# Graph attention layers, token ranking and feed-forward over four graphs

A Trainium2 kernel in raw Bass, and a series of changes to it. Each change is traced through the code, then its result is given.

The kernel handles four graphs of 1024 rows, with graph 0 and graph 3 written out and graphs 1 and 2 in a `Fori` loop. Each engine runs its own stream, with eight steps per graph on all but GpSimd, and counting semaphores such as `l0_acts`, `h_lo`, `l1_made`, `y_made` and `picked` are all that orders one stream against another. TensorE multiplies high and low halves of the operands into PSUM, ScalarE applies the activations, and VectorE forms the sums and low halves. Among the small rotating buffers are four `exp0` slots, two `relu0` slots and two `xa` slots. While graph `b` goes through its layers, the input tiles of graph `b + 1` are scanned in `xa`, and graph `b - 1` is ranked from `spread_ps`, PSUM banks 5 and 6. The chosen tokens then go through a feed-forward stage, and a second program, `build_full`, follows the lead program.

## The inputs

The reference program's inputs, by name, type and shape:

~~~text
x: float32 [4, 1024, 1024]
ctx_512: float32 [4, 1024, 256]
L0_xattn_W0: float32 [8, 256, 128]
L0_xattn_a_self0: float32 [8, 128]
L0_xattn_a_neigh0: float32 [8, 128]
L0_xattn_b0: float32 [8, 128]
L0_xattn_W1: float32 [8, 1024, 128]
L0_xattn_a_self1: float32 [8, 128]
L0_xattn_a_neigh1: float32 [8, 128]
L0_xattn_b1: float32 [8, 128]
L0_ffn_Wr: float32 [1024, 1]
L0_ffn_br: float32 [1]
L0_ffn_W1: float32 [1024, 4096]
L0_ffn_b1: float32 [4096]
L0_ffn_W2: float32 [4096, 1024]
L0_ffn_b2: float32 [1024]
~~~

## The kernel

This version passes the check below. Parts that the changes do not touch are left out, as marked.

~~~python
from contextlib import ExitStack
import concourse.bass as bass
from concourse import mybir
F32 = mybir.dt.float32
F32R = mybir.dt.float32r
I32 = mybir.dt.int32
U32 = mybir.dt.uint32
ALU = mybir.AluOpType
ACT = mybir.ActivationFunctionType
AX = mybir.AxisListType
P = 128
B, N, D = 4, 1024, 1024
FI = 256
H, FO = 8, 128
FF = 4096
TOP = N // 8
NT = N // P
KI = FI // P
KD = D // P
HALF = 512
NV = 5
GROUP = 256
GT = GROUP // P
CAP = N // 2
CT = CAP // P
NQ = CAP // GROUP
SLOTS = 2 * CT
GS = 2 * GT
NF = FF // P
FG = 4
MASK = -1.0e10
LRELU = 0.2
EPS = 1e-5
RSQRT_MAGIC = float(0x5F3759DF)
PARTS = [(0, 0), (0, 1), (1, 0)]
ROUNDINGS = 6.5e-7
UNDERFLOW = 200.0
LOOP_STEPS = 155
POOL_STEPS = 4
MASK_STEPS, FEAT_STEPS, HEAD_STEPS, ROW_STEPS, END_STEPS = 24, 8, 11, 8, 87
LAYER_STEPS = NT * FEAT_STEPS + H * (HEAD_STEPS + NT * ROW_STEPS)
class Names:
    pass
class Count:
    def __init__(self, sem):
        self.sem, self.base, self.n, self.loops = sem, 0, 0, []
    def inc(self, instruction):
        self.n += 1
        return instruction.then_inc(self.sem, 1)
    def value(self):
        return self.base + self.n
    def enter(self, i, first, each):
        self.loops.append((self.base, self.n, each))
        self.base, self.n = (i - first) * each + (self.base + self.n), 0
    def leave(self, turns):
        self.base, n, each = self.loops.pop()
        assert self.n == each, (self.n, each)
        self.n = n + turns * each
def rsqrt(dve, step, v, y, t):
    step(dve.tensor_scalar(y.bitcast(I32), v.bitcast(I32), -0.5, RSQRT_MAGIC, ALU.mult, ALU.add))
    for _ in range(4):
# ... lines 62 to 64 left out
        step(dve.tensor_tensor(y, y, t, ALU.mult))
def make_constants(sb, sem):
    k = Names()
    k.ident = sb("ident", [P, P])
    k.ones = sb("ones", [P, P])
    k.below = sb("below", [P, P])
    k.slot_i = sb("slot_i", [P, P], I32)
    k.slot = sb("slot", [P, P])
    k.row_i = sb("row_i", [P, NT], I32)
    k.row = sb("row", [P, NT])
    pool_made, dve_made = sem("pool_made"), sem("dve_made")
    def pool(e):
# ... lines 77 to 79 left out
        e.wait_ge(pool_made, 3)
        e.affine_select(out=k.ident[:], in_=k.ident[:], compare_op=ALU.is_equal, fill=0.0, base=0,
                        pattern=[[1, P]], channel_multiplier=-1).then_inc(pool_made, 1)
        e.affine_select(out=k.below[:], in_=k.below[:], compare_op=ALU.is_gt, fill=0.0, base=0,
                        pattern=[[-1, P]], channel_multiplier=1).then_inc(pool_made, 1)
        e.iota(k.slot_i[:], [[1, P]], base=0, channel_multiplier=0).then_inc(pool_made, 1)
        e.iota(k.row_i[:], [[P, NT]], base=0, channel_multiplier=1).then_inc(pool_made, 1)
    k.pool = pool
    def dve(e):
        e.wait_ge(pool_made, 7)
        e.tensor_copy(k.slot[:], k.slot_i[:]).then_inc(dve_made, 1)
        e.tensor_copy(k.row[:], k.row_i[:]).then_inc(dve_made, 1)
        e.wait_ge(dve_made, 2)
    k.dve = dve
    def pe(e):
        e.wait_ge(dve_made, 2)
    k.pe = pe
    return k
def make_ending(nc, sb, big, late, sem, k, a, out, feat_dram, ps):
    s = Names()
    s.index = sb("index", [P, NT], U32)
    s.row = sb("row_now", [P, NT])
    s.wr_sum = sb("wr_sum", [P, 1])
    s.br = sb("br", [P, 1])
    s.bn = sb("bn", [P, 2, 2, 6])
    s.stats = sb("stats", [P, NT, 2])
    s.dot = sb("dot", [P, NT])
    s.var = sb("var", [P, NT])
    s.rstd = sb("rstd", [P, NT])
    s.tmp = sb("tmp", [P, NT])
    s.scale = sb("scale", [P, NT])
    s.shift = sb("shift", [P, NT])
    s.values = sb("values", [P, NT, NV])
    s.ranks = sb("ranks", [P, NT, 3])
    s.rank = sb("rank", [P, NT])
    s.same = sb("same", [P, P])
    s.chosen = sb("chosen", [P, B * NV])
    s.token = sb("token", [P, B, 2], U32)
    s.weight = sb("weight", [P, B])
    with ExitStack() as place:
        s.w2s = [late(place, "fw2_hi", [P, FG, D], F32R), late(place, "fw2_lo", [P, FG, D], F32R)]
    s.x1 = big("x1", [P, NT, D])
    s.xin = big("xin", [P, 2, D])
    s.wr = big("wr", [P, D])
    s.diag = big("diag", [P, NT, P])
    spread_ps = ps[:, 5:7].rearrange("p a b -> p (a b)")
    s.products = spread_ps
    counted = s.diag[:].rearrange("p t c -> p (t c)")
    pick_ps = ps[:, 7, 0:NV]
    s.x_in = [sem("x_in0"), sem("x_in1")]
# ... lines 130 to 136 left out
    s.onehot_made = sem("onehot_made")
    s.picked = sem("picked")
    s.v = Count(sem("dve_step"))
    def done(ins):
        s.v.inc(ins)
        nc.vector.wait_ge(s.v.sem, s.v.value())
    s.done = done
    def sp_consts(e):
        e.dma_start(s.wr[:], a.wr.to_broadcast([P, D])).then_inc(s.consts_in, 16)
        e.dma_start(s.br[:], a.br.rearrange("(a o) -> a o", a=1).to_broadcast([P, 1])).then_inc(s.consts_in, 16)
    s.sp_consts = sp_consts
    def dve_consts(e):
        e.wait_ge(s.consts_in, 32)
        done(e.reduce_sum(s.wr_sum[:], s.wr[:], axis=AX.X))
        done(e.memset(s.ranks[:], 0.0))
        done(e.tensor_copy(s.row[:], k.row[:]))
    s.dve_consts = dve_consts
    def sp_tile(e, b, t, first=False):
        if not first:
            e.wait_ge(s.x1_made, b * NT + t - 1)
        e.dma_start(s.xin[:, t % 2], a.x[bass.ds((b * NT + t) * P, P), :]).then_inc(s.x_in[t % 2], 16)
    s.sp_tile = sp_tile
    def pool_gather(e, b, t):
        e.indirect_dma_start(out=s.x1[:, t].bitcast(U32), out_offset=None, in_=feat_dram,
                             in_offset=bass.IndirectOffsetOnAxis(ap=s.index[:, t:t + 1], axis=0),
                             ).then_inc(s.feat_in, 16)
    s.pool_gather = pool_gather
    def pool_add(e, b, t):
        e.wait_ge(s.x_in[t % 2], b * (NT // 2 * 16) + (t // 2 + 1) * 16)
        e.wait_ge(s.feat_in, (b * NT + NT) * 16)
        e.tensor_tensor(s.x1[:, t], s.x1[:, t], s.xin[:, t % 2], ALU.add).then_inc(s.x1_made, 1)
    s.pool_add = pool_add
    def dve_tile(e, b, t):
# ... lines 170 to 172 left out
        e.wait_ge(s.v.sem, s.v.value())
        s.v.inc(e.tensor_tensor_reduce(out=s.products, in0=s.x1[:, t], in1=s.wr[:], scale=1.0, scalar=0.0,
                                       op0=ALU.mult, op1=ALU.add, accum_out=s.dot[:, t:t + 1]))
        done(e.bn_aggr(s.stats[:, t], s.bn[:, t % 2].rearrange("p h s -> p (h s)")))
    s.dve_tile = dve_tile
# ... lines 178 to 197 left out
    def act_base(e, b, t):
        e.wait_ge(s.diag_made, b * NT + NT)
        e.activation(s.x1[:, t], s.x1[:, t], ACT.Identity, scale=s.scale[:, t:t + 1],
                     bias=s.shift[:, t:t + 1]).then_inc(s.base_made, 1)
    s.act_base = act_base
    def sp_base(e, b, t):
        e.wait_ge(s.base_made, b * NT + t + 1)
        e.dma_start(out[bass.ds((b * NT + t) * P, P), :], s.x1[:, t]).then_inc(s.base_out, 16)
    s.sp_base = sp_base
    def pe_spread(e, b):
        e.wait_ge(s.diag_made, b * NT + NT)
        for t in range(NT):
            ins = e.matmul(spread_ps[:, t * P:(t + 1) * P], k.ones[:], s.diag[:, t], start=True, stop=True)
        ins.then_inc(s.spread, 1)
    s.pe_spread = pe_spread
    def dve_rank(e, b, t):
        if t == 0:
            e.wait_ge(s.spread, b + 1)
        own, at = s.values[:, t, 1:2], t * P
        if t:
            s.v.inc(e.tensor_scalar(counted[:, 0:at], spread_ps[:, 0:at], own, 0.0, ALU.is_ge, ALU.add,
                                    accum_out=s.ranks[:, t, 0:1]))
        s.v.inc(e.tensor_scalar(counted[:, at:], spread_ps[:, at:], own, 0.0, ALU.is_gt, ALU.add,
                                accum_out=s.ranks[:, t, 1:2]))
        done(e.scalar_tensor_tensor(out=s.same[:], in0=spread_ps[:, at:at + P], scalar=own, in1=k.below[:],
                                    op0=ALU.is_equal, op1=ALU.mult, accum_out=s.ranks[:, t, 2:3]))
    s.dve_rank = dve_rank
    def dve_onehot(e, b):
        done(e.reduce_sum(s.rank[:], s.ranks[:], axis=AX.X))
        for t in range(NT):
            e.tensor_scalar(s.diag[:, t], k.slot[:], s.rank[:, t:t + 1], None,
                            ALU.is_equal).then_inc(s.onehot_made, 1)
    s.dve_onehot = dve_onehot
    def pe_pick(e, b):
        e.wait_ge(s.onehot_made, b * NT + NT)
        for t in range(NT):
            ins = e.matmul(pick_ps, s.diag[:, t], s.values[:, t], start=(t == 0), stop=(t == NT - 1))
        ins.then_inc(s.picked, 1)
    s.pe_pick = pe_pick
    def dve_chosen(e, b):
        e.wait_ge(s.picked, b + 1)
        done(e.tensor_copy(s.chosen[:, bass.ds(b * NV, NV)], pick_ps))
    s.dve_chosen = dve_chosen
    return s
def make_ffn(nc, big, sem, k, s, a, out, feat_dram, ps):
    f = Names()
    NTOK = B * TOP
    NO = 2 * B
    NGRP = NF // FG
# ... lines 247 to 272 left out
    def groups(e, turn):
        turn(0, True)
        with e.Fori(1, NGRP) as i:
            turn(i, False)
    def sp_biases(e):
        with nc.allow_non_contiguous_dma(reason="the bias by partition, 16 KB"):
            e.dma_start(b1[:], a.fb1.rearrange("(c p) -> p c", p=P)).then_inc(bias_in, 16)
        e.dma_start(b2[:], a.fb2.rearrange("(a d) -> a d", a=1).to_broadcast([P, D])).then_inc(bias_in, 16)
# ... lines 281 to 327 left out
    def w1_low(e, c, j, first):
        e.wait_ge(w1_hi, c + 1)
        if not first:
            e.wait_ge(up_made, c - 1)
        e.tensor_tensor(w1s[1][:, j % 2], w1[:, j], w1s[0][:, j % 2].bitcast(F32), ALU.subtract).then_inc(w1_lo, 1)
    def dve(e):
# ... lines 334 to 356 left out
        def w2_low(c, j, i, first):
            e.wait_ge(w2_hi, c + 1)
            if not first:
                e.wait_ge(down_made, i * NO)
            e.tensor_tensor(w2s[1][:, j], w2[:, j], w2s[0][:, j].bitcast(F32), ALU.subtract).then_inc(w2_lo, 1)
        def turn(i, first=False, last=False):
            for j in range(FG):
                c = i * FG + j
# ... lines 365 to 391 left out
    def act(e):
        def w1_high(i, j, first=False):
            e.wait_ge(w1_in[j], (i + 1) * 16)
            if not first:
                e.wait_ge(up_made, i * FG + j - 1)
            e.activation(w1s[0][:, j % 2], w1[:, j], ACT.Copy).then_inc(w1_hi, 1)
# ... lines 398 to 404 left out
        e.wait_ge(wl_soft, 1)
        e.activation(wl[:], ps[:, 4, 0:P], ACT.Exp, bias=soft[:, 1:2], accum_out=soft[:, 2:3]).then_inc(wl_exp, 1)
        e.wait_ge(bias_in, 32)
        e.wait_ge(s.base_out, B * NT * 16)
        def turn(i, first=False, last=False):
            for j in range(FG):
                c = i * FG + j
# ... lines 412 to 417 left out
                e.wait_ge(up_made, c + 1)
                if not (first and j < 2):
                    e.wait_ge(hid_lo, c - 1)
                e.activation(hid[:, j % 2], ps[:, j % 2], ACT.Gelu, bias=b1c(i, j)).then_inc(gelu, 1)
                e.wait_ge(gelu, c + 1)
                e.activation(hids[0][:, j], hid[:, j % 2], ACT.Copy).then_inc(hid_hi, 1)
            if not last:
                for j in range(2):
                    w1_high(i + 1, j)
        def b1c(i, j):
            return b1[:, i * FG + j:i * FG + j + 1] if isinstance(i, int) else b1[:, bass.ds(i * FG + j, 1)]
        turn(0, first=True)
        with e.Fori(1, NGRP - 1) as i:
            turn(i)
        turn(NGRP - 1, last=True)
    f.act = act
    def pe(e):
# ... lines 435 to 447 left out
        def turn(i, first):
            for j in range(FG):
                c = i * FG + j
                e.wait_ge(w1_lo, c + 1)
                if not (first and j < 2):
                    e.wait_ge(gelu, c - 1)
                for kk in range(KD):
                    for n, (w, x) in enumerate(PARTS):
                        ins = e.matmul(ps[:, j % 2], w1s[w][:, j % 2, kk], fxT[x][:, kk],
                                       start=(kk == 0 and n == 0), stop=(kk == KD - 1 and n == 2))
                ins.then_inc(up_made, 1)
            for o in range(NO):
                b, h = o // 2, o % 2
                if not (first and o < 2):
                    e.wait_ge(added, i * NO + o - 1)
                for j in range(FG):
                    if o == 0:
                        e.wait_ge(w2_lo, i * FG + j + 1)
                        e.wait_ge(hid_lo, i * FG + j + 1)
                    for n, (w, x) in enumerate(PARTS):
                        ins = e.matmul(ps[:, 2 + o % 2], hids[w][:, j, b * P:(b + 1) * P],
                                       w2s[x][:, j, h * HALF:(h + 1) * HALF],
                                       start=(j == 0 and n == 0), stop=(j == FG - 1 and n == 2))
                ins.then_inc(down_made, 1)
        groups(e, turn)
    f.pe = pe
    return f
def build_lead(nc, a, out, rows_dram, argmax_dram, place_dram, flag):
    LEAD_AT = {S: (2 * S, 2 * S + 1) for S in range(NT // 2)}
    CHUNKS_G1 = {1: range(0, 3), 2: range(3, 6), 3: range(6, KD)}
    CHUNKS_NEXT_G0 = {6: range(KD)}
    ARGMAX_AT, LEADS_AT, ROWS_AT = 3, 4, 5
    TILE_AT = {4: range(0, 4), 5: range(4, NT)}
    LOAD_AT = {2 + i: (2 * i, 2 * i + 1) for i in range(NT // 2)}
    NORM_AT, RANK_AT = 6, 7
    BASE_AT = {6: range(0, 4), 7: range(4, NT)}
    Q_W0, Q_B0, Q_W1, Q_CTX, Q_A0, Q_A1, Q_LEAD = 0, 2, 3, 11, 12, 13, 14
    with ExitStack() as ctx:
        def sem(name):
            return ctx.enter_context(nc.semaphore(name))
        def maker(stack):
            return lambda name, shape, dt=F32: stack.enter_context(nc.sbuf_tensor(name, shape, dt))
        def late(stack, name, shape, dt):
            return stack.enter_context(nc.sbuf_tensor(name, shape, dt))
        ps = ctx.enter_context(nc.psum_tensor("ps", [P, 8, HALF], F32))
        small = maker(ctx)
        k = make_constants(small, sem)
        b0 = small("b0", [P, H])
        att_sq = small("att_sq", [P, FO])
        bounds = small("bounds", [P, P])
        total = small("total", [P, 2])
        q = small("q", [P, 16])
        lead_sq = small("lead_sq", [P, NT])
        top = small("top", [P, NT, 8])
        top_at = small("top_at", [P, NT, 8], U32)
# ... lines 503 to 532 left out
        with ExitStack() as layers:
# ... lines 534 to 538 left out
            cx = big("cx", [P, CT, FI])
            cs = big("cs", [P, 2 * FI])
            cxT = [big("cxT_hi", [P, KI, GROUP], F32R), big("cxT_lo", [P, KI, GROUP], F32R)]
            hT = [big("hT_hi", [P, 2, KD, GROUP], F32R), big("hT_lo", [P, 2, KD, GROUP], F32R)]
# ... lines 543 to 568 left out
        def over_graphs(e, body):
            body(0, first=True)
            with e.Fori(1, B - 1) as b:
                body(b)
            body(B - 1, last=True)
        def pe_turn(e, b, gq, first=False):
            g = b * NQ + gq
            e.wait_ge(cx_in, (b + 1) * (CT * 16))
            if not first:
                e.wait_ge(cx_lo, g)
            for r in range(GT):
                for c in range(KI):
                    ins = e.transpose(ps[:, 4, (c * GT + r) * P:(c * GT + r + 1) * P],
                                      cx[:, gq * GT + r, c * P:(c + 1) * P], k.ident[:])
            ins.then_inc(cx_turned, 1)
        def act_turned(e, g, first=False):
            e.wait_ge(cx_turned, g + 1)
            if not first:
                e.wait_ge(l0_made, g * KD)
            e.activation(cxT[0][:], ps[:, 4].rearrange("p (c r) -> p c r", c=KI), ACT.Copy).then_inc(cx_hi, 1)
        def dve_turned(e, g):
            e.wait_ge(cx_hi, g + 1)
            e.tensor_tensor(cxT[1][:], ps[:, 4].rearrange("p (c r) -> p c r", c=KI),
                            cxT[0][:].bitcast(F32), ALU.subtract).then_inc(cx_lo, 1)
        def sp_square(e, n, first=False):
            if not first:
                e.wait_ge(cs_squared, n)
            e.dma_start(cs[:].rearrange("p (r f) -> p r f", r=2),
                        a.ctx[bass.ds(n * (2 * P), 2 * P), :].rearrange("(r p) f -> p r f", p=P)).then_inc(cs_in, 16)
        def act_square(e, n):
            e.wait_ge(cs_in, (n + 1) * 16)
            column = ctx_sq[:, n:n + 1] if isinstance(n, int) else ctx_sq[:, bass.ds(n, 1)]
            e.activation(cs[:], cs[:], ACT.Square, accum_out=column).then_inc(cs_squared, 1)
        def pe_layer0(e, g, c):
            n = g * KD + c
            if c == 0:
                e.wait_ge(cx_lo, g + 1)
            if not (isinstance(n, int) and n < 2):
                e.wait_ge(l0_acts, 2 * (n - 1))
            for kk in range(KI):
                for i, (w, x) in enumerate(PARTS):
                    ins = e.matmul(ps[:, c % 2, 0:GROUP], w0s[w][:, kk, c * P:(c + 1) * P], cxT[x][:, kk],
                                   start=(kk == 0 and i == 0), stop=(kk == KI - 1 and i == 2))
            ins.then_inc(l0_made, 1)
        def act_layer0(e, g, c):
            n = g * KD + c
            e.wait_ge(l0_made, n + 1)
            if not (isinstance(n, int) and n < 2):
                e.wait_ge(h_sum, n - 1)
            if not (isinstance(n, int) and n < 4):
                e.wait_ge(h_lo, n - 3)
            z = ps[:, c % 2, 0:GROUP]
            e.activation(relu0[:, c % 2], z, ACT.Relu, bias=b0[:, c:c + 1]).then_inc(l0_acts, 1)
            e.activation(exp0[:, c % 4], z, ACT.Exp, bias=b0[:, c:c + 1]).then_inc(l0_acts, 1)
        def dve_layer0(e, g, c, u):
            n = g * KD + c
            e.wait_ge(l0_acts, 2 * (n + 1))
            e.scalar_tensor_tensor(out=exp0[:, c % 4], in0=exp0[:, c % 4], scalar=1.0, in1=relu0[:, c % 2],
                                   op0=ALU.min, op1=ALU.add).then_inc(h_sum, 1)
        def act_high0(e, g, c, u):
            e.wait_ge(h_sum, g * KD + c + 1)
            if not (isinstance(g, int) and g < 2):
                e.wait_ge(l1_made, (g - 1) * GS)
            e.activation(hT[0][:, u, c], exp0[:, c % 4], ACT.Copy, bias=-1.0).then_inc(h_high, 1)
        def dve_low0(e, g, c, u):
            e.wait_ge(h_high, g * KD + c + 1)
            e.scalar_tensor_tensor(out=hT[1][:, u, c], in0=exp0[:, c % 4], scalar=-1.0,
                                   in1=hT[0][:, u, c].bitcast(F32), op0=ALU.add,
                                   op1=ALU.subtract).then_inc(h_lo, 1)
        def pe_layer1(e, b, S):
            g, r, h, u = b * NQ + S // GS, S // 2 % GT, S % 2, S // GS % 2
            n = b * SLOTS + S
            if S % GS == 0:
                e.wait_ge(h_lo, (g + 1) * KD)
            if not (isinstance(n, int) and n < 2):
                e.wait_ge(l1_acts, 2 * (n - 1))
            z = ps[:, 2 + h]
            cols = slice(h * HALF, (h + 1) * HALF)
            e.matmul(z, b1_rows[:], b1s[:, cols], start=True, stop=False)
            for kk in range(KD):
                for i, (w, x) in enumerate(PARTS):
                    ins = e.matmul(z, hT[w][:, u, kk, r * P:(r + 1) * P], w1s[x][:, kk, cols], start=False,
                                   stop=(kk == KD - 1 and i == 2))
            ins.then_inc(l1_made, 1)
        def act_layer1(e, b, S):
            n, h, r = b * SLOTS + S, S % 2, S // 2
            e.wait_ge(l1_made, n + 1)
            if not (isinstance(n, int) and n < 2):
                e.wait_ge(y_made, n - 1)
            e.activation(relu1[:, h], ps[:, 2 + h], ACT.Relu).then_inc(l1_acts, 1)
            if not (isinstance(b, int) and b * CT + r < 2):
                e.wait_ge(y_out[r % 2], b * (CT // 2 * 16) + r // 2 * 16)
            e.activation(y[:, r % 2, h * HALF:(h + 1) * HALF], ps[:, 2 + h], ACT.Exp).then_inc(l1_acts, 1)
        def dve_layer1(e, b, S):
            n, h, r = b * SLOTS + S, S % 2, S // 2
            e.wait_ge(l1_acts, 2 * (n + 1))
            yh = y[:, r % 2, h * HALF:(h + 1) * HALF]
            e.scalar_tensor_tensor(out=yh, in0=yh, scalar=1.0, in1=relu1[:, h], op0=ALU.min,
                                   op1=ALU.add).then_inc(y_made, 1)
        def sp_rows(e, b, r):
            e.wait_ge(y_made, b * SLOTS + 2 * r + 2)
            e.dma_start(rows_dram[bass.ds((b * CT + r) * P, P), :], y[:, r % 2].bitcast(U32)).then_inc(y_out[r % 2], 16)
        def sp_lead(e, n, first=False, par=0):
            if not first:
                e.wait_ge(xa_squared, n - 1)
                e.wait_ge(xa_read, n - 1)
            e.dma_start(xa[:, par], a.x[bass.ds(n * P, P), :]).then_inc(xa_in[par], 16)
        def dve_lead(e, b, t):
            e.wait_ge(xa_in[t % 2], b * (NT // 2 * 16) + (t // 2 + 1) * 16)
            x = xa[:, t % 2]
            v.inc(e.tensor_copy(l_first[:, t:t + 1], x[:, 0:1]))
            done(e.max(top[:, t], x))
            v.inc(e.tensor_tensor(l_gap[:, t:t + 1], top[:, t, 1:2], top[:, t, 0:1], ALU.subtract))
            e.max_index(top_at[:, t], top[:, t], x).then_inc(xa_read, 1)
        def act_squares(e, b, t):
            e.wait_ge(xa_in[t % 2], b * (NT // 2 * 16) + (t // 2 + 1) * 16)
            if not (isinstance(b, int) and b + t == 0):
                e.wait_ge(xa_squared, b * NT + t)
            e.activation(s.products, xa[:, t % 2], ACT.Square, accum_out=lead_sq[:, t:t + 1]).then_inc(xa_squared, 1)
        def dve_argmax(e, b, first=False):
            e.wait_ge(xa_read, b * NT + NT)
            if not first:
                e.wait_ge(argmax_out, b * 16)
                e.wait_ge(index_in, b * (NT * 16))
            v.inc(e.tensor_copy(argmax_own[:], top_at[:, :, 0]))
            done(e.tensor_copy(argmax_f[:], top_at[:, :, 0]))
            done(e.tensor_scalar(argmax_f[:], argmax_f[:], lead_row[:, 0:1], None, ALU.add))
            v.inc(e.tensor_scalar(lead_row[:], lead_row[:], float(N), None, ALU.add))
            e.tensor_copy(argmax[:], argmax_f[:]).then_inc(argmax_made, 1)
            e.wait_ge(v.sem, v.value())
        def dve_leads(e, b):
            e.wait_ge(xa_squared, b * NT + NT)
            e.wait_ge(v.sem, v.value())
            first_max = top[:, :, 0]
            done(e.tensor_scalar(l_var[:], lead_sq[:], 1.0 / D, EPS, ALU.mult, ALU.add))
            rsqrt(e, done, l_var[:], l_rstd[:], l_tmp[:])
            done(e.scalar_tensor_tensor(out=l_gap[:], in0=first_max, scalar=ROUNDINGS, in1=l_gap[:],
# ... lines 706 to 709 left out
        def sp_argmax(e, b):
            e.wait_ge(argmax_made, b + 1)
            with nc.allow_non_contiguous_dma(reason="4 KB of row numbers"):
                e.dma_start(argmax_dram[bass.ds(b * N, N), :].rearrange("(t p) o -> p (t o)", p=P),
                            argmax_own[:]).then_inc(argmax_out, 16)
        def pool_step(e, first=False):
            if not first:
                e.wait_ge(pool_steps.sem, pool_steps.value())
            pool_steps.inc(e.tensor_tensor(pool_mark[:], k.ones[:, 0:1], k.ones[:, 0:1], ALU.mult))
# ... lines 719 to 727 left out
        def split_7(e, x, to):
            v.inc(e.tensor_scalar(bits[:, 0], x, P - 1, None, ALU.bitwise_and))
            done(e.tensor_scalar(bits[:, 1], x, 7, None, ALU.logical_shift_right))
            done(e.tensor_copy(to, bits[:]))
        def dve_pairs(e, b, first=False):
# ... lines 733 to 739 left out
            for t in range(NT):
                e.tensor_scalar(s.diag[:, t], k.slot[:], parts[:, 0, t:t + 1], None, ALU.is_equal).then_inc(pairs_made, 1)
                e.tensor_scalar(upper[:, t], k.slot[:, 0:NT], parts[:, 1, t:t + 1], None,
                                ALU.is_equal).then_inc(pairs_made, 1)
        def pe_count(e, b):
            e.wait_ge(pairs_made, (b + 1) * (2 * NT))
# ... lines 746 to 748 left out
        def dve_present(e, b):
            e.wait_ge(pairs_counted, b + 1)
            e.tensor_scalar(present[:, 0:NT], count_ps, 1.0, None, ALU.min).then_inc(present_made, 1)
# ... lines 752 to 758 left out
        def dve_place(e, b, first=False):
# ... lines 760 to 773 left out
            for t in range(NT):
                e.tensor_scalar(s.diag[:, t], k.slot[:], parts[:, 0, t:t + 1], None, ALU.is_equal).then_inc(list_ready, 1)
                e.tensor_scalar(listed_rows[:, t], k.slot[:, 0:CT], parts[:, 1, t:t + 1], wanted[:, t:t + 1],
                                ALU.is_equal, ALU.mult).then_inc(list_ready, 1)
        def sp_places(e, b):
            e.wait_ge(table_made, b + 1)
            with nc.allow_non_contiguous_dma(reason="4 KB of places"):
                e.dma_start(place_dram[bass.ds(b * N, N), :].rearrange("(t p) o -> p (t o)", p=P),
                            place_out[:]).then_inc(table_out, 16)
# ... lines 783 to 809 left out
        def dve_move_index(e, b):
            e.wait_ge(slot_in, (b + 1) * (NT * 16))
            e.wait_ge(v.sem, v.value())
            e.tensor_copy(s.index[:], next_index[:]).then_inc(index_moved, 1)
# ... lines 814 to 841 left out
            def root(x):
                rsqrt(e, done, x, root_y, root_t)
                done(e.tensor_tensor(x, x, root_y, ALU.mult))
                done(e.tensor_scalar(x, x, 1.01, None, ALU.mult))
# ... lines 846 to 873 left out
        def _(e):
# ... lines 875 to 886 left out
                e.dma_start(w1_raw[:, c].rearrange("p (h o) -> p h o", h=H), a.w1[:, c]
                            ).then_inc(w_in[1 + c // (KD // 2)], 16)
                if c == 1:
                    sp_argmax(e, 0)
            s.sp_consts(e)
            sp_places(e, 0)
            def graph(b, first=False, last=False):
                for S in range(SLOTS):
                    if S in LEAD_AT and not last:
                        for t in LEAD_AT[S]:
                            sp_lead(e, (b + 1) * NT + t, par=t % 2)
                    if S == 0 and first:
                        e.wait_ge(w0_lo, KI)
                        for t in range(2):
                            s.sp_tile(e, 0, t, first=True)
                    if S < NT // 2:
                        sp_square(e, b * (NT // 2) + S, first=first and S == 0)
                    if S == NT // 2 and last:
                        e.wait_ge(cs_squared, B * NT // 2)
                        for i, src in enumerate((a.as0, a.an0, a.as1, a.an1)):
                            e.dma_start(att[i % 2 * H:(i % 2 + 1) * H, i // 2], src).then_inc(att_in, 16)
                    if S == ARGMAX_AT and not last:
                        sp_argmax(e, b + 1)
                    if S == ROWS_AT and not last:
                        sp_places(e, b + 1)
                    if not first:
                        for t in LOAD_AT.get(S, ()):
                            s.sp_tile(e, b - 1, t + 2)
                        for t in BASE_AT.get(S - 1, ()):
                            s.sp_base(e, b - 1, t)
                    if S % 2:
                        sp_rows(e, b, S // 2)
                if not first:
                    for t in BASE_AT[SLOTS - 1]:
                        s.sp_base(e, b - 1, t)
            over_graphs(e, graph)
            for t in range(2, NT):
                s.sp_tile(e, B - 1, t)
            for t in range(NT):
                s.sp_base(e, B - 1, t)
            f.sp(e)
        @block.gpsimd
        def _(e):
            def gather(b):
# ... lines 931 to 938 left out
                for t in range(NT):
                    s.pool_add(e, b, t)
            def graph(b, first=False, last=False):
                if not first:
                    gather(b - 1)
                if not last:
                    pool_twice(e, b + 1)
                    pool_rows(e, b + 1)
                if not first:
                    e.wait_ge(s.base_out, b * (NT * 16))
# ... lines 949 to 952 left out
            with e.Fori(1, B - 1) as b:
                pool_steps.enter(b, 1, POOL_STEPS)
                graph(b)
                pool_steps.leave(B - 2)
            graph(B - 1, last=True)
            gather(B - 1)
            f.pool(e)
        @block.vector
        def _(e):
# ... lines 962 to 984 left out
            def w1_low(c):
                e.wait_ge(w1_hi, c + 1)
                e.tensor_tensor(w1s[1][:, c], w1_raw[:, c], w1s[0][:, c].bitcast(F32), ALU.subtract).then_inc(w1_lo, 1)
# ... lines 988 to 991 left out
            dve_present(e, 0)
            w1_low(3)
            dve_place(e, 0, first=True)
            w1_low(4)
            dve_list(e, 0, first=True)
            for c in range(5, KD):
                w1_low(c)
            dve_turned(e, 0)
            for c in range(KD):
                dve_layer0(e, 0, c, 0)
                dve_low0(e, 0, c, 0)
            s.dve_consts(e)
            def chunks(g, cs, u):
                for c in cs:
                    dve_layer0(e, g, c, u)
                    if c > cs[0]:
                        dve_low0(e, g, c - 1, u)
                for c in cs[-1:]:
                    dve_low0(e, g, c, u)
            def graph(b, first=False, last=False):
                for S in range(SLOTS):
                    tiles = () if first else TILE_AT.get(S, ())
                    if S == 0:
                        dve_turned(e, b * NQ + 1)
                    chunks(b * NQ + 1, CHUNKS_G1.get(S, ()), 1)
                    if not last:
                        for t in LEAD_AT.get(S, ()):
                            dve_lead(e, b + 1, t)
                        if S == ARGMAX_AT:
                            dve_argmax(e, b + 1)
                        if S == LEADS_AT:
                            dve_leads(e, b + 1)
                        if S == ROWS_AT:
                            dve_pairs(e, b + 1)
                            if tiles:
                                s.dve_tile(e, b - 1, tiles[0])
                            dve_present(e, b + 1)
                            if tiles:
                                s.dve_tile(e, b - 1, tiles[1])
                            dve_place(e, b + 1)
                            if tiles:
                                s.dve_tile(e, b - 1, tiles[2])
                            dve_list(e, b + 1)
                            tiles = tiles[3:]
                        if S == min(CHUNKS_NEXT_G0):
                            dve_turned(e, b * NQ + 2)
                        chunks(b * NQ + 2, CHUNKS_NEXT_G0.get(S, ()), 0)
                    for t in tiles:
                        s.dve_tile(e, b - 1, t)
                    if S == NORM_AT:
                        if not first:
                            s.dve_norm(e, b - 1)
                        dve_move_index(e, b)
                    if S == RANK_AT and not first:
                        for t in range(NT):
                            s.dve_rank(e, b - 1, t)
                        s.dve_onehot(e, b - 1)
                    if first and S >= 4:
                        for i in range((S - 4) * 3, min((S - 3) * 3, KI + H)):
                            dve_bound_weights(e, i)
                    dve_layer1(e, b, S)
                if not first:
                    s.dve_chosen(e, b - 1)
            graph(0, first=True)
            with e.Fori(1, B - 1) as b:
                v.enter(b, 1, LOOP_STEPS)
                graph(b)
                v.leave(B - 2)
            graph(B - 1, last=True)
            dve_verdict(e)
            for t in range(NT):
# ... lines 1063 to 1070 left out
        def _(e):
# ... lines 1072 to 1083 left out
            for c in range(KD):
                act_layer0(e, 0, c)
                act_high0(e, 0, c, 0)
            def chunks(g, cs, u):
                for c in cs:
                    act_layer0(e, g, c)
                    if c > cs[0]:
                        act_high0(e, g, c - 1, u)
                for c in cs[-1:]:
                    act_high0(e, g, c, u)
            def graph(b, first=False, last=False):
                for S in range(SLOTS):
                    if S == 0:
                        act_turned(e, b * NQ + 1)
                    chunks(b * NQ + 1, CHUNKS_G1.get(S, ()), 1)
                    if not last:
                        if S == min(CHUNKS_NEXT_G0):
                            act_turned(e, b * NQ + 2)
                        chunks(b * NQ + 2, CHUNKS_NEXT_G0.get(S, ()), 0)
                    if not last and S in LEAD_AT:
                        if S == 0 and not first:
                            e.wait_ge(y_made, b * SLOTS)
                        for t in LEAD_AT[S]:
                            act_squares(e, b + 1, t)
                    act_layer1(e, b, S)
                    if S < NT // 2:
                        act_square(e, b * (NT // 2) + S)
                    if not first:
                        for t in BASE_AT.get(S, ()):
                            s.act_base(e, b - 1, t)
            over_graphs(e, graph)
            for t in range(NT):
                s.act_base(e, B - 1, t)
            f.act(e)
        @block.tensor
        def _(e):
            def choose(b):
                pe_count(e, b)
                pe_place(e, b)
                pe_list(e, b)
            k.pe(e)
            choose(0)
            pe_turn(e, 0, 0, first=True)
            e.wait_ge(w0_lo, KI)
            for c in range(KD):
                pe_layer0(e, 0, c)
            e.wait_ge(b1_made, 2)
            e.wait_ge(w1_lo, KD)
            def graph(b, first=False, last=False):
                for S in range(SLOTS):
                    if S == 0:
                        pe_turn(e, b, 1)
                    for c in CHUNKS_G1.get(S, ()):
                        pe_layer0(e, b * NQ + 1, c)
                    if not last:
                        if S == min(CHUNKS_NEXT_G0):
                            pe_turn(e, b + 1, 0)
                        for c in CHUNKS_NEXT_G0.get(S, ()):
                            pe_layer0(e, b * NQ + 2, c)
                    pe_layer1(e, b, S)
                    if S == ROWS_AT and not last:
                        choose(b + 1)
                    if not first:
                        if S == NORM_AT:
                            s.pe_spread(e, b - 1)
                        if S == RANK_AT:
                            s.pe_pick(e, b - 1)
            over_graphs(e, graph)
            pe_verdict(e)
            s.pe_spread(e, B - 1)
            s.pe_pick(e, B - 1)
            f.pe(e)
def build_full(nc, a, out, rows_dram, flag):
    mask_dram = nc.dram_tensor("mask", (B * N, N), F32, kind="Internal").ap()
    hidden_dram = nc.dram_tensor("hidden", (B * N, D), F32, kind="Internal").ap()
    rows_f32 = nc.dram_tensor("full_rows", (B * N, D), U32, kind="Internal").ap()
    with ExitStack() as ctx:
        def sem(name):
            return ctx.enter_context(nc.semaphore(name + "_full"))
        def maker(stack):
            return lambda name, shape, dt=F32: stack.enter_context(nc.sbuf_tensor(name + "_full", shape, dt))
        def late(stack, name, shape, dt):
            return stack.enter_context(nc.sbuf_tensor(name + "_full", shape, dt))
        ps = ctx.enter_context(nc.psum_tensor("ps_full", [P, 8, HALF], F32))
# ... lines 1168 to 1170 left out
        var, rstd, tmp = small("m_var", [P, 1]), small("m_rstd", [P, 1]), small("m_tmp", [P, 1])
        own, top, low = small("own", [P, 1]), small("row_max", [P, 1]), small("row_max_neg", [P, 1])
        total, inverse = small("row_sum", [P, 1]), small("row_inv", [P, 1])
        self_all, neigh_all = small("self_all", [P, NT, H]), small("neigh_all", [P, NT, H])
# ... lines 1175 to 1201 left out
        LAYERS = [
# ... lines 1203 to 1205 left out
        def flat(x):
            return x.rearrange("h o -> (h o)").rearrange("(a d) -> a d", a=1).to_broadcast([P, D])
# ... lines 1208 to 1225 left out
        def _(e):
            def program(e):
# ... lines 1228 to 1237 left out
                    def tile(b, t, n):
                        e.wait_ge(f_free, n + 1)
                        e.dma_start(rows_in[:, 0:K * P], src[bass.ds((b * NT + t) * P, P), :]).then_inc(f_in, 16)
                    def row(b, h, t, n):
                        e.dma_start(mask[:], mask_dram[bass.ds((b * NT + t) * P, P), :]).then_inc(t_in, 16)
                        e.wait_ge(t_rows, n + 1)
                        e.dma_start(dst[bass.ds((b * NT + t) * P, P), bass.ds(h * FO, FO)], res[:]).then_inc(t_out, 16)
# ... lines 1245 to 1247 left out
                for t in range(2):
                    s.sp_tile(e, 0, t, first=True)
                def graph(b, last=False):
                    for t in range(2, NT if last else NT + 2):
                        s.sp_tile(e, b, t)
                    for t in range(NT):
                        s.sp_base(e, b, t)
# ... lines 1255 to 1364 left out
                def graph(b, first=False):
                    if not first:
                        e.wait_ge(index_made, b)
                    e.tensor_copy(s.index[:], s.row[:]).then_inc(index_made, 1)
                    for t in range(NT):
                        s.dve_tile(e, b, t)
                    s.dve_norm(e, b)
                    for t in range(NT):
                        s.dve_rank(e, b, t)
                    s.dve_onehot(e, b)
                    s.dve_chosen(e, b)
# ... lines 1376 to 1383 left out
        def _(e):
            def program(e):
                def row(b, h, t, n):
                    e.wait_ge(t_scores, n + 1)
                    e.activation(prob[:], score[:], ACT.Exp, bias=low[:, 0:1], accum_out=total[:]).then_inc(t_probs, 1)
                    e.wait_ge(t_low, n + 1)
                    e.activation(below0[:], below0[:], ACT.Exp).then_inc(t_exp, 1)
# ... lines 1391 to 1437 left out
def build(nc, a, out):
    rows_dram = nc.dram_tensor("layer_rows", (B * CAP, D), U32, kind="Internal").ap()
    argmax_dram = nc.dram_tensor("argmax_rows", (B * N, 1), U32, kind="Internal").ap()
    place_dram = nc.dram_tensor("places", (B * N, 1), U32, kind="Internal").ap()
    with ExitStack() as ctx:
        flag = ctx.enter_context(nc.sbuf_tensor("flag", [P, 1], I32))
        build_lead(nc, a, out, rows_dram, argmax_dram, place_dram, flag)
        build_full(nc, a, out, rows_dram, flag)
def kernel(**inputs):
# ... lines 1447 to 1452 left out
    def dram(name):
        x = _np.ascontiguousarray(inputs[name])
        arrays[f"in_{name}_dram"] = x
        return nc.dram_tensor(f"in_{name}_dram", x.shape, _mybir.dt.from_np(x.dtype), kind="ExternalInput").ap()
    def by_chunk(w):
        return w.rearrange("h (k p) o -> p k h o", p=P)
    def as_row(w, axes):
        return w.rearrange(f"{axes} -> ({axes})").rearrange("(a d) -> a d", a=1)
# ... lines 1461 to 1469 left out
    out = nc.dram_tensor("out_0_dram", (B, N, D), F32, kind="ExternalOutput").ap()
# ... lines 1471 to 1474 left out
~~~

## The check

Each version is built for the chip and then run in the instruction-level simulator with its race detector on. The run must end, and the outputs must be finite and agree with the reference within bounds. A version can fail by a data race (a PSUM bank conflict among them), a semaphore race, a deadlock, NaN or inf, wrong values, a read of memory that it has not written, or a refusal by the build. The simulator fills memory that was never written with NaN and refuses most reads of bytes that still belong to an earlier tile.

## Change 1, to the kernel above

~~~diff
--- before.py
+++ after.py
@@ -1102,7 +1102,7 @@
                         chunks(b * NQ + 2, CHUNKS_NEXT_G0.get(S, ()), 0)
                     if not last and S in LEAD_AT:
                         if S == 0 and not first:
-                            e.wait_ge(y_made, b * SLOTS)
+                            e.wait_ge(s.picked, b)
                         for t in LEAD_AT[S]:
                             act_squares(e, b + 1, t)
                     act_layer1(e, b, S)
~~~

At `S == 0` of each middle graph, the ScalarE stream now waits for `s.picked` to reach `b`, instead of `y_made` to reach `b * SLOTS`, before `act_squares` writes `s.products`. Two things are to be checked: whether every earlier `dve_rank` read of `spread_ps` is over when that write starts, and whether `s.picked` reaches `b` without needing any ScalarE instruction behind the wait.

`s.products` is `spread_ps`, PSUM banks 5 and 6. In graph `b`, VectorE's step 7 runs `dve_rank(e, b - 1, t)`, which ends in `done`, and then `dve_onehot`. `pe_pick` waits for those eight `onehot_made` increments before it raises `s.picked`. With `s.picked` at `b`, every read up to graph `b - 1` is over.

The increment that takes `s.picked` to 1 is that of `pe_pick(e, 0)`, which TensorE issues in graph 1 at `S == RANK_AT`, step 7. ScalarE asks for it in step 0 of graph 1. So far ScalarE has run `act_layer0` for groups 0, 1 and 2, 24 calls, so `l0_acts` is 48. Group 3 begins in step 1, behind the wait.

TensorE's step 1 issues `pe_layer0` for n = 24, 25 and 26, and `e.wait_ge(l0_acts, 2 * (n - 1))` asks for 46, 48 and 50. The third needs `act_layer0` of n = 24. ScalarE cannot issue it before TensorE's step 7, and TensorE cannot leave step 1, so neither moves again.

Verdict: it deadlocks.

Result: the version deadlocked.

~~~text
DeadlockException: Deadlock detected!
simulate(): machine quiescent with 18 timeline(s) still parked — deadlock:
  Core 0: ACT waits for PE, PE waits for ACT.
  The program has branches, so an instruction said to be still to come may never run.
  Core 0: ACT is stuck at I-9407 (FusedRegOps, just before kernel.py:687): picked (Sem112) is 0 and must be >= 1. PE I-5369 (Matmult, kernel.py:234) would add 1, but comes 329 instructions after I-4943, where PE is stuck; 2 more instructions would add to it.
  Core 0: PE is stuck at I-4943 (Matmult, kernel.py:610): l0_acts (Sem176) is 48 and must be >= 50. ACT I-3750 (Activation, kernel.py:621) would add
~~~

## Change 2, to the kernel above

~~~diff
--- before.py
+++ after.py
@@ -681,10 +681,8 @@
             v.inc(e.tensor_tensor(l_gap[:, t:t + 1], top[:, t, 1:2], top[:, t, 0:1], ALU.subtract))
             e.max_index(top_at[:, t], top[:, t], x).then_inc(xa_read, 1)
         def act_squares(e, b, t):
-            e.wait_ge(xa_in[t % 2], b * (NT // 2 * 16) + (t // 2 + 1) * 16)
-            if not (isinstance(b, int) and b + t == 0):
-                e.wait_ge(xa_squared, b * NT + t)
-            e.activation(s.products, xa[:, t % 2], ACT.Square, accum_out=lead_sq[:, t:t + 1]).then_inc(xa_squared, 1)
+            e.wait_ge(xa_read, b * NT + t + 1)
+            e.activation(xa[:, t % 2], xa[:, t % 2], ACT.Square, accum_out=lead_sq[:, t:t + 1]).then_inc(xa_squared, 1)
         def dve_argmax(e, b, first=False):
             e.wait_ge(xa_read, b * NT + NT)
             if not first:
~~~

`act_squares` now writes its squares over `xa[:, t % 2]` instead of `s.products`, and waits on `xa_read` in place of `xa_in` and `xa_squared`. Two things are to be checked: whether `xa_read` at `b * NT + t + 1` means the tile has landed and every `dve_lead` read of it is over, and whether VectorE reaches that `max_index` without needing a ScalarE instruction behind the wait.

`dve_lead` first waits on `xa_in[t % 2]`, so its reads follow the landing of the tile. Three instructions read `xa`: `tensor_copy`, `max` and `max_index`. `done(e.max(top[:, t], x))` waits out the first two, and `xa_read` rises when `max_index` completes. VectorE's queue is strict FIFO by the Trainium skill's page "PSUM — Partial Sum Buffer", so the count `b * NT + t + 1` belongs to this tile and no reader remains. Neighbouring tiles use different slots and `lead_sq` columns, so the dropped `xa_squared` wait has nothing left to order. `sp_lead` still refills a slot only after `xa_squared` and `xa_read` reach n - 1, tile n - 2.

In each step ScalarE issues `act_turned` and `chunks` before `act_squares`. VectorE reaches `dve_lead` of step S after `dve_turned`, `chunks` of that step and `dve_layer1` of step S - 1, whose ScalarE partners all precede the wait. `dve_layer1` of step S, which needs the `act_layer1` behind the wait, follows `dve_lead`. The loads need squares of earlier steps only. The calls for graph 0 stand in lines left out; there the kernel before already made `act_squares` of tile t + 2 wait, through `sp_lead`, for `dve_lead` of tile t.

Verdict: it passes the check.

Result: the version passed the check.

## Change 3, on top of change 2

This one passes the check and is taken as given; a later change starts from it.

~~~diff
--- before.py
+++ after.py
@@ -35,9 +35,9 @@
 PARTS = [(0, 0), (0, 1), (1, 0)]
 ROUNDINGS = 6.5e-7
 UNDERFLOW = 200.0
-LOOP_STEPS = 155
+LOOP_STEPS = 162
 POOL_STEPS = 4
-MASK_STEPS, FEAT_STEPS, HEAD_STEPS, ROW_STEPS, END_STEPS = 24, 8, 11, 8, 87
+MASK_STEPS, FEAT_STEPS, HEAD_STEPS, ROW_STEPS, END_STEPS = 24, 8, 11, 8, 94
 LAYER_STEPS = NT * FEAT_STEPS + H * (HEAD_STEPS + NT * ROW_STEPS)
 class Names:
     pass
@@ -110,7 +110,7 @@
     s.scale = sb("scale", [P, NT])
     s.shift = sb("shift", [P, NT])
     s.values = sb("values", [P, NT, NV])
-    s.ranks = sb("ranks", [P, NT, 3])
+    s.ranks = sb("ranks", [P, NT, 4])
     s.rank = sb("rank", [P, NT])
     s.same = sb("same", [P, P])
     s.chosen = sb("chosen", [P, B * NV])
@@ -217,10 +217,13 @@
         if t:
             s.v.inc(e.tensor_scalar(counted[:, 0:at], spread_ps[:, 0:at], own, 0.0, ALU.is_ge, ALU.add,
                                     accum_out=s.ranks[:, t, 0:1]))
-        s.v.inc(e.tensor_scalar(counted[:, at:], spread_ps[:, at:], own, 0.0, ALU.is_gt, ALU.add,
-                                accum_out=s.ranks[:, t, 1:2]))
+        if t < NT - 1:
+            s.v.inc(e.tensor_scalar(counted[:, at + P:], spread_ps[:, at + P:], own, 0.0, ALU.is_gt, ALU.add,
+                                    accum_out=s.ranks[:, t, 1:2]))
+        s.v.inc(e.tensor_scalar(counted[:, at:at + P], spread_ps[:, at:at + P], own, 0.0, ALU.is_gt, ALU.add,
+                                accum_out=s.ranks[:, t, 2:3]))
         done(e.scalar_tensor_tensor(out=s.same[:], in0=spread_ps[:, at:at + P], scalar=own, in1=k.below[:],
-                                    op0=ALU.is_equal, op1=ALU.mult, accum_out=s.ranks[:, t, 2:3]))
+                                    op0=ALU.is_equal, op1=ALU.mult, accum_out=s.ranks[:, t, 3:4]))
     s.dve_rank = dve_rank
     def dve_onehot(e, b):
         done(e.reduce_sum(s.rank[:], s.ranks[:], axis=AX.X))
@@ -475,10 +478,9 @@
 def build_lead(nc, a, out, rows_dram, argmax_dram, place_dram, flag):
     LEAD_AT = {S: (2 * S, 2 * S + 1) for S in range(NT // 2)}
     CHUNKS_G1 = {1: range(0, 3), 2: range(3, 6), 3: range(6, KD)}
-    CHUNKS_NEXT_G0 = {6: range(KD)}
+    CHUNKS_NEXT_G0 = {6: range(0, 4), 7: range(4, KD)}
     ARGMAX_AT, LEADS_AT, ROWS_AT = 3, 4, 5
     TILE_AT = {4: range(0, 4), 5: range(4, NT)}
-    LOAD_AT = {2 + i: (2 * i, 2 * i + 1) for i in range(NT // 2)}
     NORM_AT, RANK_AT = 6, 7
     BASE_AT = {6: range(0, 4), 7: range(4, NT)}
     Q_W0, Q_B0, Q_W1, Q_CTX, Q_A0, Q_A1, Q_LEAD = 0, 2, 3, 11, 12, 13, 14
@@ -671,7 +673,6 @@
         def sp_lead(e, n, first=False, par=0):
             if not first:
                 e.wait_ge(xa_squared, n - 1)
-                e.wait_ge(xa_read, n - 1)
             e.dma_start(xa[:, par], a.x[bass.ds(n * P, P), :]).then_inc(xa_in[par], 16)
         def dve_lead(e, b, t):
             e.wait_ge(xa_in[t % 2], b * (NT // 2 * 16) + (t // 2 + 1) * 16)
@@ -897,6 +898,10 @@
                         e.wait_ge(w0_lo, KI)
                         for t in range(2):
                             s.sp_tile(e, 0, t, first=True)
+                    if not first:
+                        for t in range(S * NT // SLOTS * 2, (S * NT // SLOTS + 1) * 2):
+                            if t < NT:
+                                s.sp_tile(e, b - 1, t + 2)
                     if S < NT // 2:
                         sp_square(e, b * (NT // 2) + S, first=first and S == 0)
                     if S == NT // 2 and last:
@@ -908,8 +913,6 @@
                     if S == ROWS_AT and not last:
                         sp_places(e, b + 1)
                     if not first:
-                        for t in LOAD_AT.get(S, ()):
-                            s.sp_tile(e, b - 1, t + 2)
                         for t in BASE_AT.get(S - 1, ()):
                             s.sp_base(e, b - 1, t)
                     if S % 2:
@@ -1002,9 +1005,7 @@
             def chunks(g, cs, u):
                 for c in cs:
                     dve_layer0(e, g, c, u)
-                    if c > cs[0]:
-                        dve_low0(e, g, c - 1, u)
-                for c in cs[-1:]:
+                for c in cs:
                     dve_low0(e, g, c, u)
             def graph(b, first=False, last=False):
                 for S in range(SLOTS):
@@ -1098,12 +1099,10 @@
                         if S == min(CHUNKS_NEXT_G0):
                             act_turned(e, b * NQ + 2)
                         chunks(b * NQ + 2, CHUNKS_NEXT_G0.get(S, ()), 0)
-                    if not last and S in LEAD_AT:
-                        if S == 0 and not first:
-                            e.wait_ge(y_made, b * SLOTS)
-                        for t in LEAD_AT[S]:
+                    act_layer1(e, b, S)
+                    if not last:
+                        for t in LEAD_AT.get(S, ()):
                             act_squares(e, b + 1, t)
-                    act_layer1(e, b, S)
                     if S < NT // 2:
                         act_square(e, b * (NT // 2) + S)
                     if not first:
@@ -1134,13 +1133,13 @@
                     for c in CHUNKS_G1.get(S, ()):
                         pe_layer0(e, b * NQ + 1, c)
                     if not last:
+                        if S == ROWS_AT:
+                            choose(b + 1)
                         if S == min(CHUNKS_NEXT_G0):
                             pe_turn(e, b + 1, 0)
                         for c in CHUNKS_NEXT_G0.get(S, ()):
                             pe_layer0(e, b * NQ + 2, c)
                     pe_layer1(e, b, S)
-                    if S == ROWS_AT and not last:
-                        choose(b + 1)
                     if not first:
                         if S == NORM_AT:
                             s.pe_spread(e, b - 1)
~~~

## Change 4, to the kernel above

~~~diff
--- before.py
+++ after.py
@@ -1100,12 +1100,10 @@
                         if S == min(CHUNKS_NEXT_G0):
                             act_turned(e, b * NQ + 2)
                         chunks(b * NQ + 2, CHUNKS_NEXT_G0.get(S, ()), 0)
-                    if not last and S in LEAD_AT:
-                        if S == 0 and not first:
-                            e.wait_ge(y_made, b * SLOTS)
-                        for t in LEAD_AT[S]:
+                    act_layer1(e, b, S)
+                    if not last:
+                        for t in LEAD_AT.get(S, ()):
                             act_squares(e, b + 1, t)
-                    act_layer1(e, b, S)
                     if S < NT // 2:
                         act_square(e, b * (NT // 2) + S)
                     if not first:
~~~

ScalarE now runs `act_layer1` before `act_squares` in each step, and the `y_made` wait at `S == 0` is removed. Two things are to be checked: whether the remaining waits order the first `act_squares` write of `s.products` after the previous graph's `dve_rank` reads of `spread_ps`, and whether `sp_lead` and `dve_leads` still get their `xa_squared` counts without a circular wait.

`s.products` is `spread_ps`. In step 7 of graph `b - 1` VectorE runs `dve_rank` for graph `b - 2`, whose `done` waits out the reads, and then `dve_onehot`. TensorE's `pe_pick` in that step waits for all eight `onehot_made` increments, and `pe_layer1(e, b, 0)` stands behind it in the TensorE stream. `act_layer1(e, b, 0)` waits for `l1_made` at 8b + 1, the increment of that very layer, and `act_squares` now follows that wait. The write therefore starts after the reads. Graph 0 runs no `dve_rank`, so graph 1 has none to await. `dve_tile` also writes `s.products`, in steps 4 and 5, after `dve_leads` has waited for the squares.

`sp_lead` of tile n asks for `xa_squared` at n - 1, a square from an earlier step, and `dve_leads` in step 4 asks for squares ending in step 3. The `act_layer1` of step S now ahead of them needs `y_made` at 8b + S - 1, VectorE's step S - 2, `y_out` from rows of an earlier step, and TensorE's chunks of step S. VectorE enters those chunks after `dve_lead` of step S - 1, whose loads need squares of step S - 2. Every edge leads backwards, so no circle closes.

Verdict: it passes the check.

Result: the version passed the check.

## Change 5, on top of change 3

~~~diff
--- before.py
+++ after.py
@@ -1099,10 +1099,12 @@
                         if S == min(CHUNKS_NEXT_G0):
                             act_turned(e, b * NQ + 2)
                         chunks(b * NQ + 2, CHUNKS_NEXT_G0.get(S, ()), 0)
+                    if not last and S in LEAD_AT:
+                        if S == 0 and not first:
+                            e.wait_ge(s.picked, b)
+                        for t in LEAD_AT[S]:
+                            act_squares(e, b + 1, t)
                     act_layer1(e, b, S)
-                    if not last:
-                        for t in LEAD_AT.get(S, ()):
-                            act_squares(e, b + 1, t)
                     if S < NT // 2:
                         act_square(e, b * (NT // 2) + S)
                     if not first:
~~~

ScalarE now runs `act_squares` before `act_layer1` in each step, with a new wait at `S == 0` of the middle graphs for `s.picked` to reach `b`. Two things are to be checked: whether the `pe_pick` that brings `s.picked` to `b` can run before that graph's `act_layer1` calls, and whether `dve_lead` can raise `xa_read` for each tile before that step's `act_layer1`.

TensorE raises `s.picked` to 1 in `pe_pick(e, 0)`, at `S == RANK_AT`, step 7 of graph 1. ScalarE asks for that in step 0 of graph 1, ahead of `act_layer1` and of the group 3 chunks in steps 1 to 3. In the version it starts from, `act_layer0` runs for group 0 before the graphs, and in graph 0 for group 1 and for group 2 over steps 6 and 7. That is 24 calls, so `l0_acts` is 48.

TensorE passes step 0, since `pe_layer1(e, 1, 0)` needs `h_lo` at 24 and `l1_acts` at 14, and graph 0 left 24 and 16. In step 1, `pe_layer0` asks for `l0_acts` at 46, 48 and 50 for n = 24, 25 and 26. The third waits for `act_layer0` of n = 24, which stands behind ScalarE's wait, and `pe_pick` stands behind the third. The circle is closed.

`dve_lead` of step 0 precedes `dve_layer1` on VectorE, and its tiles 16 and 17 need `xa_squared` at 15 and 16, given in graph 0. `xa_read` can rise, but ScalarE never gets as far as asking for it.

Verdict: it deadlocks.

Result: the version deadlocked.

~~~text
DeadlockException: Deadlock detected!
simulate(): machine quiescent with 18 timeline(s) still parked — deadlock:
  Core 0: ACT waits for PE, PE waits for ACT.
  The program has branches, so an instruction said to be still to come may never run.
  Core 0: ACT is stuck at I-9389 (FusedRegOps, just before kernel.py:686): picked (Sem112) is 0 and must be >= 1. PE I-5337 (Matmult, kernel.py:237) would add 1, but comes 329 instructions after I-4911, where PE is stuck; 2 more instructions would add to it.
  Core 0: PE is stuck at I-4911 (Matmult, kernel.py:612): l0_acts (Sem176) is 48 and must be >= 50. ACT I-3730 (Activation, kernel.py:623) would ad
~~~
